# Whole-model kernel in direct Bass (embedding, attention, coupled FFN): revised semaphore waits on the Vector and Scalar engines

A Trainium2 kernel in raw Bass, reviewed for correctness before it was run.

## The reference

~~~python
import numpy as np
import jax
import jax.numpy as jnp
def _softmax(x, axis=-1):
    return jax.nn.softmax(x, axis=axis)
def _gelu(x):
    return jax.nn.gelu(x, approximate=True)
def _silu(x):
    return jax.nn.silu(x)
def _sigmoid(x):
    return jax.nn.sigmoid(x)
def _layernorm(x, axis=-1, eps=1e-05):
    m = jnp.mean(x, axis=axis, keepdims=True)
    v = jnp.var(x, axis=axis, keepdims=True)
    return (x - m) / jnp.sqrt(v + eps)
def _scatter_add(tgt, idx, src, axis=0):
    return tgt.at[idx].add(src)
def _segment_sum(src, seg, n):
    return jax.ops.segment_sum(src, seg, n)
kernel_name = 'mk_lm_tower_d1_tok_ids1024_r4_e623d8'
def setup_inputs(seed: int=0):
    np.random.seed(seed)
    _w = jnp.asarray
    def _rec_inputs():
        import jax
        import jax.numpy as jnp
        _rk = jax.random.key(seed)
        x = jax.random.randint(jax.random.fold_in(_rk, 1), (16, 128), 0, 30521, jnp.int32)
        mask_BS_i1_0 = jnp.where(jnp.ones((16, 128), dtype=bool), 1, 0).astype(jnp.int32)
        return (x, mask_BS_i1_0)
    x, mask_BS_i1_0 = _rec_inputs()
    def _L0_tok_setup():
        import jax, jax.numpy as jnp
        import numpy as np
        EPS = 1e-05
        key = jax.random.key(seed)
        ks = jax.random.split(key, 5)
        B, S, V, H, P, T = (32, 128, 30522, 256, 128, 2)
        input_ids = jax.random.randint(ks[0], (B, S), 0, V)
        token_type_ids = jax.random.randint(ks[1], (B, S), 0, T)
        token_W = jax.random.normal(ks[2], (V, H), dtype=jnp.float32)
        pos_W = jax.random.normal(ks[3], (P, H), dtype=jnp.float32)
        type_W = jax.random.normal(ks[4], (T, H), dtype=jnp.float32)
        ln_w = jnp.ones((H,), dtype=jnp.float32)
        ln_b = jnp.zeros((H,), dtype=jnp.float32)
        return {'input_ids': input_ids, 'token_type_ids': token_type_ids, 'token_W': token_W, 'pos_W': pos_W, 'type_W': type_W, 'ln_w': ln_w, 'ln_b': ln_b}
    _L0_tok_all = _L0_tok_setup()
    _L0_tok_in = {k: v for k, v in _L0_tok_all.items() if k in ('token_W', 'pos_W', 'type_W', 'ln_w', 'ln_b')}
    del _L0_tok_all
    def _L0_attn_setup():
        import jax, jax.numpy as jnp
        import numpy as np
        D_MODEL = 256
        N_HEADS = 16
        HEAD_D = D_MODEL // N_HEADS
        B, T = (4, 1024)
        ROPE_BASE = 10000.0
        def _rope(x):
            Bx, Tx, Dx = x.shape
            half = Dx // 2
            inv_freq = 1.0 / ROPE_BASE ** (jnp.arange(half, dtype=jnp.float32) / half)
            ang = jnp.arange(Tx, dtype=jnp.float32)[:, None] * inv_freq[None, :]
            cos, sin = (jnp.cos(ang), jnp.sin(ang))
            x1 = x[..., 0::2]
            x2 = x[..., 1::2]
            r1 = x1 * cos - x2 * sin
            r2 = x1 * sin + x2 * cos
            out = jnp.stack([r1, r2], axis=-1).reshape(Bx, Tx, Dx)
            return out
        key = jax.random.key(seed)
        k_x, k_q, k_k, k_v = jax.random.split(key, 4)
        x = jax.random.normal(k_x, (B, T, D_MODEL), dtype=jnp.float32)
        bound = np.sqrt(6.0 / (HEAD_D * N_HEADS))
        shp = (HEAD_D, HEAD_D, N_HEADS)
        w_q = jax.random.uniform(k_q, shp, jnp.float32, -bound, bound)
        w_k = jax.random.uniform(k_k, shp, jnp.float32, -bound, bound)
        w_v = jax.random.uniform(k_v, shp, jnp.float32, -bound, bound)
        return {'x': x, 'w_q': w_q, 'w_k': w_k, 'w_v': w_v}
    _L0_attn_all = _L0_attn_setup()
    _L0_attn_in = {k: v for k, v in _L0_attn_all.items() if k in ('w_q', 'w_k', 'w_v')}
    del _L0_attn_all
    def _L0_ffn_setup():
        import jax, jax.numpy as jnp
        import numpy as np
        B, S, DIM = (4, 1024, 256)
        BASE_COUPLING = 0.1
        NUM_CYCLES = 3
        def _gelu(x):
            return jax.nn.gelu(x, approximate=False)
        def _coupling_net(h, w1, b1, w2, b2, w3, b3, w4, b4):
            h = _gelu(h @ w1 + b1)
            h = _gelu(h @ w2 + b2)
            h = _gelu(h @ w3 + b3)
            return jax.nn.sigmoid(h @ w4 + b4)
        def _global_net(h, w1, b1, w2, b2, w3, b3):
            h = _gelu(h @ w1 + b1)
            h = _gelu(h @ w2 + b2)
            return jax.nn.sigmoid(h @ w3 + b3)
        def _twist(x):
            o_r, o_i, p_r, p_i = jnp.split(x, 4, axis=-1)
            return jnp.concatenate([p_r, -p_i, -o_r, o_i], axis=-1)
        key = jax.random.key(seed)
        ks = jax.random.split(key, 9)
        d = DIM
        def w(k, fan_in, fan_out):
            return jax.random.normal(k, (fan_in, fan_out), dtype=jnp.float32) / np.sqrt(fan_in).astype(np.float32)
        inp = {'x': jax.random.normal(ks[0], (B, S, d), dtype=jnp.float32)}
        cn_dims = [(d, d), (d, d // 2), (d // 2, d // 4), (d // 4, 1)]
        for i, (a, b) in enumerate(cn_dims):
            inp[f'cn_w{i + 1}'] = w(ks[1 + i], a, b)
            inp[f'cn_b{i + 1}'] = jnp.zeros((b,), dtype=jnp.float32)
        gc_dims = [(d, d // 2), (d // 2, d // 4), (d // 4, 1)]
        for i, (a, b) in enumerate(gc_dims):
            inp[f'gc_w{i + 1}'] = w(ks[5 + i], a, b)
            inp[f'gc_b{i + 1}'] = jnp.zeros((b,), dtype=jnp.float32)
        inp['adaptive_range'] = jnp.full((1,), 0.2, dtype=jnp.float32)
        return inp
    _L0_ffn_all = _L0_ffn_setup()
    _L0_ffn_in = {k: v for k, v in _L0_ffn_all.items() if k in ('cn_w1', 'cn_b1', 'cn_w2', 'cn_b2', 'cn_w3', 'cn_b3', 'cn_w4', 'cn_b4', 'gc_w1', 'gc_b1', 'gc_w2', 'gc_b2', 'gc_w3', 'gc_b3', 'adaptive_range')}
    del _L0_ffn_all
    return {'x': x, 'mask_BS_i1_0': mask_BS_i1_0, 'L0_tok_token_W': _L0_tok_in['token_W'], 'L0_tok_pos_W': _L0_tok_in['pos_W'], 'L0_tok_type_W': _L0_tok_in['type_W'], 'L0_tok_ln_w': _L0_tok_in['ln_w'], 'L0_tok_ln_b': _L0_tok_in['ln_b'], 'L0_attn_w_q': _L0_attn_in['w_q'], 'L0_attn_w_k': _L0_attn_in['w_k'], 'L0_attn_w_v': _L0_attn_in['w_v'], 'L0_ffn_cn_w1': _L0_ffn_in['cn_w1'], 'L0_ffn_cn_b1': _L0_ffn_in['cn_b1'], 'L0_ffn_cn_w2': _L0_ffn_in['cn_w2'], 'L0_ffn_cn_b2': _L0_ffn_in['cn_b2'], 'L0_ffn_cn_w3': _L0_ffn_in['cn_w3'], 'L0_ffn_cn_b3': _L0_ffn_in['cn_b3'], 'L0_ffn_cn_w4': _L0_ffn_in['cn_w4'], 'L0_ffn_cn_b4': _L0_ffn_in['cn_b4'], 'L0_ffn_gc_w1': _L0_ffn_in['gc_w1'], 'L0_ffn_gc_b1': _L0_ffn_in['gc_b1'], 'L0_ffn_gc_w2': _L0_ffn_in['gc_w2'], 'L0_ffn_gc_b2': _L0_ffn_in['gc_b2'], 'L0_ffn_gc_w3': _L0_ffn_in['gc_w3'], 'L0_ffn_gc_b3': _L0_ffn_in['gc_b3'], 'L0_ffn_adaptive_range': _L0_ffn_in['adaptive_range']}
def reference(x, mask_BS_i1_0, L0_tok_token_W, L0_tok_pos_W, L0_tok_type_W, L0_tok_ln_w, L0_tok_ln_b, L0_attn_w_q, L0_attn_w_k, L0_attn_w_v, L0_ffn_cn_w1, L0_ffn_cn_b1, L0_ffn_cn_w2, L0_ffn_cn_b2, L0_ffn_cn_w3, L0_ffn_cn_b3, L0_ffn_cn_w4, L0_ffn_cn_b4, L0_ffn_gc_w1, L0_ffn_gc_b1, L0_ffn_gc_w2, L0_ffn_gc_b2, L0_ffn_gc_w3, L0_ffn_gc_b3, L0_ffn_adaptive_range):
    import jax
    import jax.numpy as jnp
    def _L0_tok_ref(input_ids, token_type_ids, token_W, pos_W, type_W, ln_w, ln_b):
        import jax, jax.numpy as jnp
        import numpy as np
        EPS = 1e-05
        S = input_ids.shape[-1]
        te = token_W[input_ids]
        tte = type_W[token_type_ids]
        pe = pos_W[:S][None, :, :]
        e = te + tte + pe
        mean = jax.lax.stop_gradient(jnp.mean(e, axis=-1, keepdims=True))
        var = jax.lax.stop_gradient(jnp.var(e, axis=-1, keepdims=True))
        normalized = (e - mean) / jnp.sqrt(var + EPS)
        return normalized * ln_w + ln_b
    def _L0_attn_ref(x, w_q, w_k, w_v):
        import jax, jax.numpy as jnp
        import numpy as np
        D_MODEL = 256
        N_HEADS = 16
        HEAD_D = D_MODEL // N_HEADS
        B, T = (4, 1024)
        ROPE_BASE = 10000.0
        def _rope(x):
            Bx, Tx, Dx = x.shape
            half = Dx // 2
            inv_freq = 1.0 / ROPE_BASE ** (jnp.arange(half, dtype=jnp.float32) / half)
            ang = jnp.arange(Tx, dtype=jnp.float32)[:, None] * inv_freq[None, :]
            cos, sin = (jnp.cos(ang), jnp.sin(ang))
            x1 = x[..., 0::2]
            x2 = x[..., 1::2]
            r1 = x1 * cos - x2 * sin
            r2 = x1 * sin + x2 * cos
            out = jnp.stack([r1, r2], axis=-1).reshape(Bx, Tx, Dx)
            return out
        Bx, Tx, Dx = x.shape
        d = Dx // N_HEADS
        xh = x.reshape(Bx, Tx, d, N_HEADS)
        q = jnp.einsum('btqh,qdh->btdh', xh, w_q).reshape(Bx, Tx, Dx)
        k = jnp.einsum('btkh,kdh->btdh', xh, w_k).reshape(Bx, Tx, Dx)
        v = jnp.einsum('btvh,vdh->btdh', xh, w_v).reshape(Bx, Tx, Dx)
        q = _rope(q)
        k = _rope(k)
        gamma = 1.0 / jnp.sqrt(jnp.float32(Dx))
        scores = jnp.einsum('bqd,bkd->bqk', q, k) * gamma
        causal = jnp.tril(jnp.ones((Tx, Tx), dtype=bool))
        scores = jnp.where(causal[None], scores, -jnp.inf)
        attn = jax.nn.softmax(scores, axis=-1)
        y = jnp.einsum('bqt,btd->bqd', attn, v)
        return y
    def _L0_ffn_ref(x, cn_w1, cn_b1, cn_w2, cn_b2, cn_w3, cn_b3, cn_w4, cn_b4, gc_w1, gc_b1, gc_w2, gc_b2, gc_w3, gc_b3, adaptive_range):
        import jax, jax.numpy as jnp
        import numpy as np
        B, S, DIM = (4, 1024, 256)
        BASE_COUPLING = 0.1
        NUM_CYCLES = 3
        def _gelu(x):
            return jax.nn.gelu(x, approximate=False)
        def _coupling_net(h, w1, b1, w2, b2, w3, b3, w4, b4):
            h = _gelu(h @ w1 + b1)
            h = _gelu(h @ w2 + b2)
            h = _gelu(h @ w3 + b3)
            return jax.nn.sigmoid(h @ w4 + b4)
        def _global_net(h, w1, b1, w2, b2, w3, b3):
            h = _gelu(h @ w1 + b1)
            h = _gelu(h @ w2 + b2)
            return jax.nn.sigmoid(h @ w3 + b3)
        def _twist(x):
            o_r, o_i, p_r, p_i = jnp.split(x, 4, axis=-1)
            return jnp.concatenate([p_r, -p_i, -o_r, o_i], axis=-1)
        global_context = x.mean(axis=1, keepdims=True)
        gf = _global_net(global_context, gc_w1, gc_b1, gc_w2, gc_b2, gc_w3, gc_b3)
        out = x
        for _ in range(NUM_CYCLES):
            tf = _coupling_net(out, cn_w1, cn_b1, cn_w2, cn_b2, cn_w3, cn_b3, cn_w4, cn_b4)
            combined = 0.7 * gf + 0.3 * tf
            coupling = BASE_COUPLING + adaptive_range * (combined - 0.5) * 2.0
            out = out + coupling * _twist(out)
        return out
    h = _L0_tok_ref(x, mask_BS_i1_0, L0_tok_token_W, L0_tok_pos_W, L0_tok_type_W, L0_tok_ln_w, L0_tok_ln_b)
    h = h + _L0_attn_ref(_layernorm(h, axis=-1), L0_attn_w_q, L0_attn_w_k, L0_attn_w_v)
    h = h + _L0_ffn_ref(_layernorm(h, axis=-1), L0_ffn_cn_w1, L0_ffn_cn_b1, L0_ffn_cn_w2, L0_ffn_cn_b2, L0_ffn_cn_w3, L0_ffn_cn_b3, L0_ffn_cn_w4, L0_ffn_cn_b4, L0_ffn_gc_w1, L0_ffn_gc_b1, L0_ffn_gc_w2, L0_ffn_gc_b2, L0_ffn_gc_w3, L0_ffn_gc_b3, L0_ffn_adaptive_range)
    return h
_drawn_inputs = setup_inputs
def setup_inputs(seed=0):
    import zlib
    import numpy as np
    out = dict(_drawn_inputs(seed))
    spreads = {'L0_tok_ln_w': (1.0, 0.2),
     'L0_tok_ln_b': (0.0, 0.1),
     'L0_ffn_cn_b1': (0.0, 2.0),
     'L0_ffn_cn_b2': (0.0, 2.0),
     'L0_ffn_cn_b3': (0.0, 2.0),
     'L0_ffn_gc_b1': (0.0, 0.8),
     'L0_ffn_gc_b2': (0.0, 0.8)}
    factors = {'L0_attn_w_q': 8.0,
     'L0_attn_w_k': 8.0,
     'L0_ffn_cn_w1': 6.94,
     'L0_ffn_cn_w2': 5.918,
     'L0_ffn_cn_w3': 7.518,
     'L0_ffn_cn_w4': 6.514,
     'L0_ffn_gc_w1': 8.0,
     'L0_ffn_gc_w2': 8.0,
     'L0_ffn_gc_w3': 6.698}
    for name, (base, spread) in spreads.items():
        noise = np.random.default_rng([zlib.crc32(name.encode()), seed]).standard_normal(out[name].shape)
        drawn = base * np.exp(spread * noise) if base else spread * noise
        out[name] = jnp.asarray(drawn.astype(out[name].dtype))
    for name, factor in factors.items():
        out[name] = (out[name] * factor).astype(out[name].dtype)
    return out
~~~

## The kernel before

This version failed with a data race:

~~~text
RaceCondition: Single-core race (core 0)
WRITE(xf) without proper synchronization with prior op READ(xf) which is DVE instruction #397, but this WRITE is only synchronized with DVE instructions through #396.
Prior Instruction I-1429 : DVE TensorScalarPtr wait:S[mixed]>=1 out=[dt.float32@h_set:[[4096, 128], [1, 64]]] in=[dt.float32@xf_set+128:[[1024, 128], [1, 64]], dt.float32@cw_set+96:[[128, 128], [1, 1]], dt.float32@h_set:[[4096, 128], [1, 64]]] op0=AluOpType.mult reverse0=False op1=AluOpType.add reverse1=False apply_transpose=False is_tensor_scalar_addr=False is_scalar_tensor_tensor=True is_tensor_tensor_scan=False negate_second_output=False 
Current Instruction I-880 : ACT Activation wait:S[mixed]>=4 out=[dt.float32@xf_set:[[1024, 128], [1, 256]]] in=[dt.float32@h_set+1024:[[4096, 128], [1, 256]], dt.float32@x2m_set+4:[[16, 128], [1, 1]], dt.float32@x2r_set+4:[[16, 128], [1, 1]], 0] func=ActivationFunctionType.Identity 
~~~

~~~python
from contextlib import ExitStack
import numpy as np
import concourse.bass as bass
from concourse import mybir
ALU = mybir.AluOpType
ACT = mybir.ActivationFunctionType
F32 = mybir.dt.float32
I32 = mybir.dt.int32
AX = mybir.AxisListType
P = 128
NB = 16
D = 256
H = 16
HD = D // H
PAIRS = NB // 2
GROUPS = NB // 4
NG = 4 * P
CYCLES = 3
EPS = 1e-5
BASE_COUPLING = 0.1
SCORE_SCALE = 1.0 / 16.0
MASKED = -1e30
FIRST_PAIRS = 3
C_IDENT, C_COS, C_SIN, C_MASK, C_HEAD, C_SIGN = 0, P, 2 * P, 3 * P, 4 * P, 4 * P + H // 2
C_END = C_SIGN + 1
E_POS, E_TYPE0, E_TYPE1, E_LNW, E_LNB = 0, D, 2 * D, 3 * D, 4 * D
F_W1, F_W2, F_W3 = 0, 2 * D, 2 * D + 2 * P
F_G1, F_G2 = F_W3 + 64, F_W3 + 64 + 2 * P
F_W4, F_G3 = F_G2 + 64, F_G2 + 65
F_B1, F_B2, F_B3, F_B4 = F_G3 + 1, F_G3 + 3, F_G3 + 4, F_G3 + 5
F_GB1, F_GB2, F_GB3, F_AR = F_B4 + 1, F_B4 + 2, F_B4 + 3, F_B4 + 4
F_END = F_AR + 1
def tower(nc, ids, emb, consts, attn_w, ffn_w, token_w, out):
    ctx = ExitStack()
    with ctx:
        def sb(name, shape, dt=F32):
            return ctx.enter_context(nc.sbuf_tensor(name, shape, dt))
        def sem(name):
            return ctx.enter_context(nc.semaphore(name))
        ids_sb = sb("ids_sb", [P, 2 * NB], I32)
        emb_sb = sb("emb_sb", [P, 5 * D])
        con = sb("con", [P, C_END])
        aw = sb("aw", [P, 6, HD])
        fw = sb("fw", [P, F_END])
        typef = sb("typef", [P, NB])
        pos0 = sb("pos0", [P, D])
        tdiff = sb("tdiff", [P, D])
        wqkv = sb("wqkv", [P, 6, HD, H // 2])
        w1t = sb("w1t", [P, 2, D])
        w4w = sb("w4w", [64, P])
        g3w = sb("g3w", [64, P])
        half_b4 = sb("half_b4", [P, 1])
        half_gb3 = sb("half_gb3", [P, 1])
        ar03 = sb("ar03", [P, 1])
        ar07 = sb("ar07", [P, 1])
        neg_half = sb("neg_half", [P, 2])
        ones = sb("ones", [64, P])
        h = sb("h", [P, NB, D])
        x2m = sb("x2m", [P, NB])
        x2r = sb("x2r", [P, NB])
        st_e = sb("st_e", [P, 2, 6]); mv_e = sb("mv_e", [P, 2, 2]); ve_e = sb("ve_e", [P, 2]); rs_e = sb("rs_e", [P, 2])
        st_a = sb("st_a", [P, 2, 6]); mv_a = sb("mv_a", [P, 2, 2]); ve_a = sb("ve_a", [P, 2]); rs_a = sb("rs_a", [P, 2])
        st_f = sb("st_f", [P, 2, 6]); mv_f = sb("mv_f", [P, 2, 2]); ve_f = sb("ve_f", [P, 2]); rs_f = sb("rs_f", [P, 2])
        xn = sb("xn", [P, 2, 2, P])
        xT = sb("xT", [P, 2, 2, P])
        tcos = sb("tcos", [P, 2, 2, 2, P])
        tsin = sb("tsin", [P, 2, 2, 2, P])
        rot = sb("rot", [P, 2, 2, 2, P])
        v_sb = sb("v_sb", [P, 2, D])
        sc = sb("sc", [P, 2, P])
        nmax = sb("nmax", [P, 2])
        prob = sb("prob", [P, 2, P])
        psum_row = sb("psum_row", [P, 2])
        rinv = sb("rinv", [P, 2])
        probT = sb("probT", [P, 2, P])
        x2 = sb("x2", [P, 2, D])
        x2T = sb("x2T", [P, 2, 2, P])
        gsum = sb("gsum", [P, 2, NB])
        pre = sb("pre", [P, 2, NB * P])
        tw = sb("tw", [P, 2, NB * P])
        a1 = sb("a1", [P, 2, 2, NG])
        a2 = sb("a2", [P, 2, NG])
        a3 = sb("a3", [64, 2, NG])
        tz = sb("tz", [P, 2, NG])
        cpl = sb("cpl", [P, 2, 4, P])
        up = sb("up", [P, 2, NG])
        ut = sb("ut", [P, 2, NG])
        g1 = sb("g1", [P, NB]); g2 = sb("g2", [64, NB]); tg = sb("tg", [P, NB]); base = sb("base", [P, NB])
        tcol = sb("tcol", [P, CYCLES, NB])
        ccol = sb("ccol", [P, CYCLES, NB])
        cw = sb("cw", [P, 8, NB])
        xf = sb("xf", [P, 4, D])
        banks = [ctx.enter_context(nc.psum_tensor(f"bank{i}", [P, 512], F32)) for i in range(8)]
        tr_ps = banks[0][:, :].rearrange("p (j a t) -> p j a t", j=2, a=2)
        q_ps = banks[1][:, :].rearrange("p (a t) -> p a t", a=2)
        k_ps = banks[2][:, :].rearrange("p (a t) -> p a t", a=2)
        v_ps = banks[3][:, :].rearrange("p (j a i) -> p j a i", j=2, a=2)
        s_ps = banks[4][:, 0:2 * P].rearrange("p (j t) -> p j t", j=2)
        pt_ps = banks[4][:, 2 * P:4 * P].rearrange("p (j t) -> p j t", j=2)
        y_ps = banks[6][:, :].rearrange("p (j d) -> p j d", j=2)
        pre_ps = banks[5][:, :].rearrange("p (m t) -> p m t", m=2)
        tw_ps = banks[7][:, :].rearrange("p (m t) -> p m t", m=2)
        ident = con[:, C_IDENT:C_IDENT + P]
        cos_b = con[:, C_COS:C_COS + P].unsqueeze(1).broadcast_to([P, 4, P])
        sin_b = con[:, C_SIN:C_SIN + P].unsqueeze(1).broadcast_to([P, 4, P])
        mask = con[:, C_MASK:C_MASK + P]
        lnw = emb_sb[:, E_LNW:E_LNW + D]
        lnb = emb_sb[:, E_LNB:E_LNB + D]
        w1 = fw[:, F_W1:F_W1 + 2 * D].rearrange("p (k n) -> p k n", k=2)
        w2 = fw[:, F_W2:F_W2 + 2 * P].rearrange("p (k n) -> p k n", k=2)
        w3 = fw[:, F_W3:F_W3 + 64]
        gw1 = fw[:, F_G1:F_G1 + 2 * P].rearrange("p (k n) -> p k n", k=2)
        gw2 = fw[:, F_G2:F_G2 + 64]
        def w_attn(m, par):
            return wqkv[:, 2 * m + par, :, :].rearrange("p d i -> p (d i)")
        ids_in = sem("ids_in"); emb_in = sem("emb_in"); con_in = sem("con_in")
        aw_in = sem("aw_in"); fw_in = sem("fw_in"); out_done = sem("out_done")
        rows_in = [sem(f"rows_in{b}") for b in range(2 * FIRST_PAIRS)]
        rest_in = sem("rest_in")
        prep = sem("prep")
        prefilled = sem("prefilled")
        wqkv_ready = sem("wqkv_ready"); ffn_ready = sem("ffn_ready"); half_ready = sem("half_ready")
        e_stats = sem("e_stats"); e_mv = sem("e_mv"); e_var = sem("e_var"); e_rstd = sem("e_rstd")
        e_cent = sem("e_cent"); h0_ready = sem("h0_ready")
        a_stats = sem("a_stats"); a_mv = sem("a_mv"); a_var = sem("a_var"); a_rstd = sem("a_rstd")
        xn_ready = sem("xn_ready")
        xn_turned = sem("xn_turned"); xT_ready = sem("xT_ready")
        q_ready = sem("q_ready"); k_ready = sem("k_ready")
        q_parts = sem("q_parts"); k_parts = sem("k_parts"); rot_ready = sem("rot_ready")
        scored = sem("scored"); sc_ready = sem("sc_ready"); prob_ready = sem("prob_ready")
        prob_turned = sem("prob_turned"); probT_ready = sem("probT_ready")
        v_made = sem("v_made"); v_ready = sem("v_ready"); y_made = sem("y_made")
        rinv_ready = sem("rinv_ready"); h1_ready = sem("h1_ready")
        f_stats = sem("f_stats"); f_mv = sem("f_mv"); f_var = sem("f_var"); f_rstd = sem("f_rstd")
        x2_ready = sem("x2_ready"); x2_turned = sem("x2_turned"); x2T_ready = sem("x2T_ready")
        mean_ready = sem("mean_ready"); x2T_used = sem("x2T_used")
        pre_made = sem("pre_made"); tw_made = sem("tw_made")
        pre_out = sem("pre_out"); tw_out = sem("tw_out")
        g_mm = sem("g_mm"); g_act = sem("g_act"); base_ready = sem("base_ready")
        a1_ready = sem("a1_ready"); l2_made = sem("l2_made"); a2_ready = sem("a2_ready")
        l3_made = sem("l3_made"); a3_ready = sem("a3_ready"); l4_made = sem("l4_made")
        zcol_made = sem("zcol_made")
        tz_ready = sem("tz_ready"); tcol_ready = sem("tcol_ready")
        cpl_ready = sem("cpl_ready"); prod_ready = sem("prod_ready"); pre_new = sem("pre_new")
        tw_new = sem("tw_new"); small = sem("small"); xf_ready = sem("xf_ready")
        mixed = sem("mixed"); h_out = sem("h_out")
        def at_least(eng, s, v):
            if not (isinstance(v, int) and v <= 0):
                eng.wait_ge(s, v)
        def wait_alone(eng, s, v):
            v = v if isinstance(v, int) else eng.snap(v)
            eng.wait_ge(con_in, 16)
            eng.wait_ge(s, v)
        def phases(eng, body):
            body(-1, "E")
            body(0, "EX")
            body(1, "EXA")
            with eng.Fori(2, PAIRS - 1) as i:
                body(i, "EXAF")
            body(PAIRS - 1, "XAF")
            body(PAIRS, "AF")
            body(PAIRS + 1, "F")
        block = ctx.enter_context(nc.Block())
        @block.sync
        def _(sp):
            sp.dma_start(ids_sb[:, :], ids).then_inc(ids_in, 16)
            sp.dma_start(emb_sb[:, :], emb).then_inc(emb_in, 16)
            sp.dma_start(con[:, :], consts).then_inc(con_in, 16)
            sp.dma_start(aw[:, :, :], attn_w).then_inc(aw_in, 16)
            sp.dma_start(fw[:, :], ffn_w).then_inc(fw_in, 16)
            for g in range(GROUPS):
                sp.wait_ge(h_out, 4 * (g + 1))
                sp.dma_start(out[4 * g:4 * g + 4].rearrange("b t d -> t b d"),
                             h[:, 4 * g:4 * g + 4, :]).then_inc(out_done, 16)
            sp.wait_ge(out_done, 16 * GROUPS)
        @block.gpsimd
        def _(pool):
            def gather(b):
                pool.wait_ge(prefilled, b + 1)
                pool.indirect_dma_start(
                    out=h[:, b, :], out_offset=None, in_=token_w,
                    in_offset=bass.IndirectOffsetOnAxis(ap=ids_sb[:, b:b + 1], axis=0),
                    compute_op=ALU.add,
                ).then_inc(rows_in[b] if b < 2 * FIRST_PAIRS else rest_in, 16)
            pool.wait_ge(ids_in, 16)
            for b in range(4):
                gather(b)
            pool.wait_ge(prep, 5)
            def body(i, what):
                if "E" in what:
                    pool.wait_ge(e_var, i + 2)
                    at_least(pool, h0_ready, 2 * (i + 1))
                    pool.tensor_tensor(rs_e[:, :], ve_e[:, :], neg_half[:, :], ALU.pow).then_inc(e_rstd, 1)
                if "X" in what:
                    pool.wait_ge(q_parts, i + 1)
                    at_least(pool, scored, i)
                    pool.tensor_tensor(rot[:, 0, 0], tcos[:, 0, 0], tsin[:, 0, 1], ALU.subtract).then_inc(rot_ready, 1)
                    pool.tensor_tensor(rot[:, 0, 1], tcos[:, 0, 1], tsin[:, 0, 0], ALU.add).then_inc(rot_ready, 1)
                if "E" in what:
                    pool.wait_ge(a_var, i + 2)
                    at_least(pool, xn_ready, 2 * (i + 1))
                    pool.tensor_tensor(rs_a[:, :], ve_a[:, :], neg_half[:, :], ALU.pow).then_inc(a_rstd, 1)
                if "X" in what:
                    pool.wait_ge(k_parts, i + 1)
                    pool.tensor_tensor(rot[:, 1, 0], tcos[:, 1, 0], tsin[:, 1, 1], ALU.subtract).then_inc(rot_ready, 1)
                    pool.tensor_tensor(rot[:, 1, 1], tcos[:, 1, 1], tsin[:, 1, 0], ALU.add).then_inc(rot_ready, 1)
                if "A" in what:
                    pool.wait_ge(f_var, i)
                    at_least(pool, x2_ready, 2 * (i - 1))
                    pool.tensor_tensor(rs_f[:, :], ve_f[:, :], neg_half[:, :], ALU.pow).then_inc(f_rstd, 1)
                if isinstance(i, int) and i in (-1, 0):
                    for b in ((4, 5, 6, 7, 8, 9) if i < 0 else range(10, NB)):
                        gather(b)
            phases(pool, body)
        @block.tensor
        def _(pe):
            pe.wait_ge(con_in, 16)
            def body(i, what):
                if "A" in what:
                    pe.wait_ge(rot_ready, 4 * i)
                    at_least(pe, probT_ready, i - 1)
                    for j in range(2):
                        for par in range(2):
                            mm = pe.matmul(s_ps[:, j, :], rot[:, 0, par, j, :], rot[:, 1, par, j, :],
                                           start=(par == 0), stop=(par == 1))
                    mm.then_inc(scored, 1)
                if "X" in what:
                    pe.wait_ge(xn_ready, 2 * (i + 1))
                    at_least(pe, x2T_ready, i - 2)
                    for j in range(2):
                        for par in range(2):
                            mm = pe.transpose(tr_ps[:, j, par, :], xn[:, j, par, :], ident)
                    mm.then_inc(xn_turned, 1)
                if "A" in what:
                    pe.wait_ge(prob_ready, 2 * i)
                    for j in range(2):
                        mm = pe.transpose(pt_ps[:, j, :], prob[:, j, :], ident)
                    mm.then_inc(prob_turned, 1)
                if "X" in what:
                    pe.wait_ge(xT_ready, i + 1)
                    if isinstance(i, int) and i == 0:
                        pe.wait_ge(wqkv_ready, 1)
                    for m, (ps, used, made) in enumerate(((q_ps, q_parts, q_ready), (k_ps, k_parts, k_ready))):
                        at_least(pe, used, i)
                        for par in range(2):
                            mm = pe.matmul(ps[:, par, :], w_attn(m, par),
                                           xT[:, par, :, :].rearrange("p j t -> p (j t)"),
                                           start=True, stop=True)
                        mm.then_inc(made, 1)
                if "A" in what:
                    pe.wait_ge(probT_ready, i)
                    pe.wait_ge(v_ready, i)
                    at_least(pe, h1_ready, 2 * (i - 1))
                    for j in range(2):
                        mm = pe.matmul(y_ps[:, j, :], probT[:, j, :], v_sb[:, j, :], start=True, stop=True)
                    mm.then_inc(y_made, 1)
                if "X" in what:
                    at_least(pe, v_ready, i)
                    for j in range(2):
                        for par in range(2):
                            mm = pe.matmul(v_ps[:, j, par, :], xT[:, par, j, :], w_attn(2, par),
                                           start=True, stop=True)
                    mm.then_inc(v_made, 1)
                if "F" in what:
                    pe.wait_ge(x2_ready, 2 * (i - 1))
                    if "X" in what:
                        pe.wait_ge(xT_ready, i + 1)
                    else:
                        at_least(pe, x2T_ready, i - 2)
                    for j in range(2):
                        for a in range(2):
                            mm = pe.transpose(tr_ps[:, j, a, :], x2[:, j, a * P:(a + 1) * P], ident)
                    mm.then_inc(x2_turned, 1)
                    pe.wait_ge(x2T_ready, i - 1)
                    if isinstance(i, int) and i == 2 or not isinstance(i, int):
                        pe.wait_ge(ffn_ready, 4)
                    for w, ps, left, made in ((w1, pre_ps, pre_out, pre_made), (w1t, tw_ps, tw_out, tw_made)):
                        at_least(pe, left, i - 2)
                        for m in range(2):
                            for k in range(2):
                                mm = pe.matmul(ps[:, m, :], w[:, k, m * P:(m + 1) * P],
                                               x2T[:, k, :, :].rearrange("p j t -> p (j t)"),
                                               start=(k == 0), stop=(k == 1))
                        mm.then_inc(made, 1)
            phases(pe, body)
            pe.wait_ge(mean_ready, PAIRS)
            for k in range(2):
                mm = pe.matmul(banks[1][:, 0:NB], gw1[:, k, :], gsum[:, k, :], start=(k == 0), stop=(k == 1))
            mm.then_inc(g_mm, 1)
            pe.wait_ge(g_act, 1)
            pe.matmul(banks[2][0:64, 0:NB], gw2, g1[:, :], start=True, stop=True).then_inc(g_mm, 1)
            pe.wait_ge(g_act, 2)
            pe.matmul(banks[3][:, 0:NB], g3w[:, :], g2[:, :], start=True, stop=True).then_inc(g_mm, 1)
            pe.wait_ge(g_act, 3)
            items = CYCLES * GROUPS
            for n in range(items + 2):
                if n < items:
                    pe.wait_ge(a1_ready, n + 1)
                    at_least(pe, a2_ready, n - 1)
                    for k in range(2):
                        mm = pe.matmul(banks[n % 2][:, :], w2[:, k, :], a1[:, n % 2, k, :],
                                       start=(k == 0), stop=(k == 1))
                    mm.then_inc(l2_made, 1)
                if 1 <= n <= items:
                    pe.wait_ge(a2_ready, n)
                    at_least(pe, a3_ready, n - 2)
                    pe.matmul(banks[2 + (n - 1) % 2][0:64, :], w3, a2[:, (n - 1) % 2, :],
                              start=True, stop=True).then_inc(l3_made, 1)
                if n >= 2:
                    m = n - 2
                    pe.wait_ge(a3_ready, m + 1)
                    if m < items - GROUPS:
                        at_least(pe, tz_ready, m - 1)
                        pe.matmul(banks[4 + m % 2][:, :], w4w[:, :], a3[:, m % 2, :],
                                  start=True, stop=True).then_inc(l4_made, 1)
                    at_least(pe, tcol_ready, m - 1)
                    for j in range(4):
                        mm = pe.matmul(banks[6 + m % 2][:, j:j + 1], a3[:, m % 2, j * P:(j + 1) * P],
                                       fw[0:64, F_W4:F_W4 + 1], start=True, stop=True)
                    mm.then_inc(zcol_made, 1)
        @block.scalar
        def _(act):
            def body(i, what):
                if "X" in what:
                    act.wait_ge(xn_turned, i + 1)
                    at_least(act, v_made, i)
                    act.activation(xT[:, :, :, :], tr_ps.rearrange("p j a t -> p a j t"),
                                   ACT.Copy).then_inc(xT_ready, 1)
                if "A" in what:
                    for j in range(2):
                        act.wait_ge(sc_ready, 2 * (i - 1) + j + 1)
                        if j == 0:
                            at_least(act, prob_turned, i - 1)
                            at_least(act, rinv_ready, i - 1)
                        act.activation(prob[:, j, :], sc[:, j, :], ACT.Exp, bias=nmax[:, j:j + 1], scale=-1.0,
                                       accum_out=psum_row[:, j:j + 1]).then_inc(prob_ready, 1)
                    act.wait_ge(prob_turned, i)
                    at_least(act, y_made, i - 1)
                    act.activation(probT[:, :, :], pt_ps, ACT.Copy).then_inc(probT_ready, 1)
                if "X" in what:
                    act.wait_ge(v_made, i + 1)
                    at_least(act, y_made, i)
                    act.activation(v_sb[:, :, :].rearrange("p j (i a) -> p j a i", a=2), v_ps,
                                   ACT.Copy).then_inc(v_ready, 1)
                if "F" in what:
                    act.wait_ge(x2_turned, i - 1)
                    at_least(act, tw_made, i - 2)
                    at_least(act, mean_ready, i - 2)
                    act.activation(x2T[:, :, :, :], tr_ps.rearrange("p j a t -> p a j t"),
                                   ACT.Copy).then_inc(x2T_ready, 1)
                    act.wait_ge(pre_made, i - 1)
                    act.activation(pre[:, :, bass.ds((i - 2) * (2 * P), 2 * P)], pre_ps, ACT.Copy).then_inc(pre_out, 1)
                    act.wait_ge(tw_made, i - 1)
                    act.activation(tw[:, :, bass.ds((i - 2) * (2 * P), 2 * P)], tw_ps, ACT.Copy).then_inc(tw_out, 1)
            phases(act, body)
            act.wait_ge(fw_in, 16)
            act.wait_ge(half_ready, 2)
            act.wait_ge(g_mm, 1)
            act.activation(g1[:, :], banks[1][:, 0:NB], ACT.Gelu, bias=fw[:, F_GB1:F_GB1 + 1],
                           scale=1.0 / P).then_inc(g_act, 1)
            act.wait_ge(g_mm, 2)
            act.activation(g2[:, :], banks[2][0:64, 0:NB], ACT.Gelu,
                           bias=fw[0:64, F_GB2:F_GB2 + 1]).then_inc(g_act, 1)
            act.wait_ge(g_mm, 3)
            act.activation(tg[:, :], banks[3][:, 0:NB], ACT.Tanh, bias=half_gb3[:, :],
                           scale=0.5).then_inc(g_act, 1)
            items = CYCLES * GROUPS
            def first(n):
                g = n % GROUPS
                if n < GROUPS:
                    act.wait_ge(pre_out, 2 * (g + 1))
                else:
                    act.wait_ge(pre_new, n - GROUPS + 1)
                at_least(act, l2_made, n - 1)
                for k in range(2):
                    ins = act.activation(a1[:, n % 2, k, :], pre[:, k, g * NG:(g + 1) * NG], ACT.Gelu,
                                         bias=fw[:, F_B1 + k:F_B1 + k + 1])
                ins.then_inc(a1_ready, 1)
            def last(m):
                g = m % GROUPS
                if m < items - GROUPS:
                    act.wait_ge(l4_made, m + 1)
                    at_least(act, cpl_ready, m - 1)
                    act.activation(tz[:, m % 2, :], banks[4 + m % 2][:, :], ACT.Tanh, bias=half_b4[:, :],
                                   scale=0.5).then_inc(tz_ready, 1)
                act.wait_ge(zcol_made, m + 1)
                act.activation(tcol[:, m // GROUPS, 4 * g:4 * g + 4], banks[6 + m % 2][:, 0:4], ACT.Tanh,
                               bias=half_b4[:, :], scale=0.5).then_inc(tcol_ready, 1)
            first(0)
            for n in range(items + 2):
                if n + 1 < GROUPS:
                    first(n + 1)
                if n < items:
                    act.wait_ge(l2_made, n + 1)
                    at_least(act, l3_made, n - 1)
                    act.activation(a2[:, n % 2, :], banks[n % 2][:, :], ACT.Gelu,
                                   bias=fw[:, F_B2:F_B2 + 1]).then_inc(a2_ready, 1)
                if 1 <= n <= items:
                    act.wait_ge(l3_made, n)
                    at_least(act, zcol_made, n - 2)
                    act.activation(a3[:, (n - 1) % 2, :], banks[2 + (n - 1) % 2][0:64, :], ACT.Gelu,
                                   bias=fw[0:64, F_B3:F_B3 + 1]).then_inc(a3_ready, 1)
                if n >= 2:
                    last(n - 2)
                if GROUPS <= n + 1 < items:
                    first(n + 1)
                if n >= items - GROUPS + 2:
                    normalise = n - (items - GROUPS + 2)
                    g = normalise
                    at_least(act, mixed, 4 * g)
                    for j in range(4):
                        b = 4 * g + j
                        ins = act.activation(xf[:, j, :], h[:, b, :], ACT.Identity, bias=x2m[:, b:b + 1],
                                             scale=x2r[:, b:b + 1])
                    ins.then_inc(xf_ready, 1)
        @block.vector
        def _(dve):
            dve.memset(neg_half[:, :], -0.5).then_inc(prep, 1)
            dve.memset(ones[:, :], 1.0).then_inc(prep, 1)
            dve.wait_ge(ids_in, 16)
            dve.tensor_copy(typef[:, :], ids_sb[:, NB:2 * NB]).then_inc(prep, 1)
            dve.wait_ge(emb_in, 16)
            dve.tensor_tensor(pos0[:, :], emb_sb[:, E_POS:E_POS + D], emb_sb[:, E_TYPE0:E_TYPE0 + D],
                              ALU.add).then_inc(prep, 1)
            dve.tensor_tensor(tdiff[:, :], emb_sb[:, E_TYPE1:E_TYPE1 + D], emb_sb[:, E_TYPE0:E_TYPE0 + D],
                              ALU.subtract).then_inc(prep, 1)
            dve.wait_ge(prep, 5)
            for b in range(NB):
                dve.scalar_tensor_tensor(out=h[:, b, :], in0=tdiff[:, :], scalar=typef[:, b:b + 1],
                                         in1=pos0[:, :], op0=ALU.mult, op1=ALU.add).then_inc(prefilled, 1)
            dve.wait_ge(con_in, 16)
            dve.wait_ge(aw_in, 16)
            head = con[:, C_HEAD:C_HEAD + H // 2]
            dve.tensor_tensor(wqkv[:, :, :, :].rearrange("p m d i -> p (m d) i"),
                              aw[:, :, :].rearrange("p m d -> p (m d)").unsqueeze(2).broadcast_to([P, 6 * HD, H // 2]),
                              head.unsqueeze(1).broadcast_to([P, 6 * HD, H // 2]),
                              ALU.mult).then_inc(wqkv_ready, 1)
            dve.wait_ge(fw_in, 16)
            sign = con[:, C_SIGN:C_SIGN + 1]
            dve.tensor_scalar(w1t[:, 0, :], w1[:, 1, :], sign, None, ALU.mult).then_inc(ffn_ready, 1)
            dve.tensor_scalar(w1t[:, 1, :], w1[:, 0, :], sign, -1.0, ALU.mult, ALU.mult).then_inc(ffn_ready, 1)
            dve.tensor_scalar(w4w[:, :], ones[:, :], fw[0:64, F_W4:F_W4 + 1], None, ALU.mult).then_inc(ffn_ready, 1)
            dve.tensor_scalar(g3w[:, :], ones[:, :], fw[0:64, F_G3:F_G3 + 1], None, ALU.mult).then_inc(ffn_ready, 1)
            dve.tensor_scalar(half_b4[:, :], fw[:, F_B4:F_B4 + 1], 0.5, None, ALU.mult).then_inc(half_ready, 1)
            dve.tensor_scalar(half_gb3[:, :], fw[:, F_GB3:F_GB3 + 1], 0.5, None, ALU.mult).then_inc(half_ready, 1)
            dve.tensor_scalar(ar03[:, :], fw[:, F_AR:F_AR + 1], 0.3, None, ALU.mult).then_inc(prep, 1)
            dve.tensor_scalar(ar07[:, :], fw[:, F_AR:F_AR + 1], 0.7, None, ALU.mult).then_inc(prep, 1)
            def hrow(b):
                return h[:, bass.ds(b, 1), :].rearrange("p o d -> p (o d)")
            def layernorm_stats(rows, st, mv, ve, stats, mvs, var, done):
                for j in range(2):
                    dve.bn_stats(st[:, j, :], rows(j)).then_inc(stats, 1)
                for j in range(2):
                    wait_alone(dve, stats, 2 * done + j + 1)
                    dve.bn_aggr(mv[:, j, :], st[:, j, :]).then_inc(mvs, 1)
                dve.wait_ge(mvs, 2 * done + 2)
                dve.tensor_scalar(ve[:, :], mv[:, :, 1], EPS, None, ALU.add).then_inc(var, 1)
            def body(i, what):
                if "A" in what:
                    at_least(dve, prob_ready, 2 * (i - 1))
                    wait_alone(dve, scored, i)
                    for j in range(2):
                        dve.tensor_tensor_reduce(sc[:, j, :], s_ps[:, j, :], mask, -SCORE_SCALE, 3e38,
                                                 ALU.add, ALU.min, nmax[:, j:j + 1]).then_inc(sc_ready, 1)
                if "E" in what:
                    if isinstance(i, int):
                        for j in range(2):
                            dve.wait_ge(rows_in[2 * (i + 1) + j], 16)
                        if i == FIRST_PAIRS - 2:
                            dve.wait_ge(rest_in, 16 * (NB - 2 * FIRST_PAIRS))
                    rows = [hrow(2 * i + 2), hrow(2 * i + 3)]
                    layernorm_stats(lambda j: rows[j], st_e, mv_e, ve_e, e_stats, e_mv, e_var, i + 1)
                    for j in range(2):
                        dve.scalar_tensor_tensor(out=rows[j], in0=rows[j], scalar=mv_e[:, j, 0:1], in1=lnw,
                                                 op0=ALU.subtract, op1=ALU.mult).then_inc(e_cent, 1)
                if "X" in what:
                    dve.wait_ge(q_ready, i + 1)
                    at_least(dve, rot_ready, 4 * i)
                    q4 = banks[1][:, :].rearrange("p (c t) -> p c t", c=4)
                    dve.tensor_tensor(tcos[:, 0].rearrange("p a j t -> p (a j) t"), q4, cos_b, ALU.mult)
                    dve.tensor_tensor(tsin[:, 0].rearrange("p a j t -> p (a j) t"), q4, sin_b,
                                      ALU.mult).then_inc(q_parts, 1)
                if "E" in what:
                    dve.wait_ge(e_rstd, i + 2)
                    dve.wait_ge(e_cent, 2 * (i + 2))
                    for j in range(2):
                        dve.scalar_tensor_tensor(out=rows[j], in0=rows[j], scalar=rs_e[:, j:j + 1], in1=lnb,
                                                 op0=ALU.mult, op1=ALU.add).then_inc(h0_ready, 1)
                    wait_alone(dve, h0_ready, 2 * (i + 2))
                    layernorm_stats(lambda j: rows[j], st_a, mv_a, ve_a, a_stats, a_mv, a_var, i + 1)
                if "X" in what:
                    dve.wait_ge(k_ready, i + 1)
                    k4 = banks[2][:, :].rearrange("p (c t) -> p c t", c=4)
                    dve.tensor_tensor(tcos[:, 1].rearrange("p a j t -> p (a j) t"), k4, cos_b, ALU.mult)
                    dve.tensor_tensor(tsin[:, 1].rearrange("p a j t -> p (a j) t"), k4, sin_b,
                                      ALU.mult).then_inc(k_parts, 1)
                if "E" in what:
                    dve.wait_ge(a_rstd, i + 2)
                    at_least(dve, xn_turned, i + 1)
                    for j in range(2):
                        dve.tensor_scalar(xn[:, j, :, :], rows[j].rearrange("p (i a) -> p a i", a=2),
                                          mv_a[:, j, 0:1], rs_a[:, j:j + 1], ALU.subtract,
                                          ALU.mult).then_inc(xn_ready, 1)
                if "A" in what:
                    dve.wait_ge(prob_ready, 2 * i)
                    dve.reciprocal(rinv[:, :], psum_row[:, :]).then_inc(rinv_ready, 1)
                    dve.wait_ge(rinv_ready, i)
                    dve.wait_ge(y_made, i)
                    mine = [hrow(2 * i - 2), hrow(2 * i - 1)]
                    for j in range(2):
                        dve.scalar_tensor_tensor(out=mine[j], in0=y_ps[:, j, :], scalar=rinv[:, j:j + 1],
                                                 in1=mine[j], op0=ALU.mult, op1=ALU.add).then_inc(h1_ready, 1)
                    wait_alone(dve, h1_ready, 2 * i)
                    layernorm_stats(lambda j: mine[j], st_f, mv_f, ve_f, f_stats, f_mv, f_var, i - 1)
                if "F" in what:
                    dve.wait_ge(x2T_ready, i - 1)
                    dve.tensor_reduce(gsum[:, :, bass.ds(2 * i - 4, 2)], x2T[:, :, :, :], AX.X,
                                      ALU.add).then_inc(mean_ready, 1)
                if "A" in what:
                    dve.wait_ge(f_rstd, i)
                    if "F" in what:
                        dve.wait_ge(x2_turned, i - 1)
                    for j in range(2):
                        dve.tensor_scalar(x2[:, j, :], mine[j], mv_f[:, j, 0:1], rs_f[:, j:j + 1],
                                          ALU.subtract, ALU.mult).then_inc(x2_ready, 1)
                    dve.tensor_copy(x2r[:, bass.ds(2 * i - 2, 2)], rs_f[:, :])
                    dve.scalar_tensor_tensor(out=x2m[:, bass.ds(2 * i - 2, 2)], in0=mv_f[:, :, 0], scalar=-1.0,
                                             in1=rs_f[:, :], op0=ALU.mult, op1=ALU.mult).then_inc(small, 1)
            phases(dve, body)
            dve.wait_ge(g_act, 3)
            dve.wait_ge(prep, 7)
            dve.tensor_scalar(base[:, :], tg[:, :], ar07[:, :], BASE_COUPLING, ALU.mult,
                              ALU.add).then_inc(base_ready, 1)
            dve.wait_ge(base_ready, 1)
            updates = (CYCLES - 1) * GROUPS
            for n in range(updates):
                g, s = n % GROUPS, n % 2
                cols = slice(g * NG, (g + 1) * NG)
                full = n < GROUPS
                dve.wait_ge(tz_ready, n + 1)
                for j in range(4):
                    ins = dve.tensor_scalar(cpl[:, s, j, :], tz[:, s, j * P:(j + 1) * P], ar03[:, :],
                                            base[:, 4 * g + j:4 * g + j + 1], ALU.mult, ALU.add)
                ins.then_inc(cpl_ready, 1)
                dve.wait_ge(cpl_ready, n + 1)
                c = cpl[:, s].rearrange("p j t -> p (j t)").unsqueeze(1).broadcast_to([P, 2, NG])
                if full:
                    dve.wait_ge(tw_out, 2 * (g + 1))
                at_least(dve, pre_new, n)
                at_least(dve, tw_new, min(n, GROUPS))
                ins = dve.tensor_tensor(up[:, :, :], tw[:, :, cols], c, ALU.mult)
                ins.then_inc(prod_ready, 1)
                if full:
                    dve.tensor_tensor(ut[:, :, :], pre[:, :, cols], c, ALU.mult).then_inc(prod_ready, 1)
                dve.wait_ge(prod_ready, 2 * (n + 1) if full else GROUPS + n + 1)
                dve.wait_ge(a1_ready, n + 1)
                dve.tensor_tensor(pre[:, :, cols], pre[:, :, cols], up[:, :, :], ALU.add).then_inc(pre_new, 1)
                if full:
                    dve.tensor_tensor(tw[:, :, cols], tw[:, :, cols], ut[:, :, :], ALU.subtract).then_inc(tw_new, 1)
            steps = [PAIRS]
            def step(ins):
                ins.then_inc(small, 1)
                steps[0] += 1
                dve.wait_ge(small, steps[0])
            for g in range(GROUPS):
                cols = slice(4 * g, 4 * g + 4)
                dve.wait_ge(tcol_ready, updates + g + 1)
                step(dve.scalar_tensor_tensor(out=ccol[:, :, cols], in0=tcol[:, :, cols], scalar=ar03[:, :],
                                              in1=base[:, cols].unsqueeze(1).broadcast_to([P, CYCLES, 4]),
                                              op0=ALU.mult, op1=ALU.add))
                c1, c2, c3 = (ccol[:, k, cols] for k in range(CYCLES))
                c12, alpha2, beta2, c3b, c3a, alpha, beta, nbeta = (cw[:, k, cols] for k in range(8))
                step(dve.tensor_tensor(c12, c1, c2, ALU.mult))
                dve.tensor_scalar(alpha2, c12, -1.0, 1.0, ALU.mult, ALU.add).then_inc(small, 1)
                steps[0] += 1
                step(dve.tensor_tensor(beta2, c1, c2, ALU.add))
                dve.tensor_tensor(c3b, c3, beta2, ALU.mult).then_inc(small, 1)
                steps[0] += 1
                step(dve.tensor_tensor(c3a, c3, alpha2, ALU.mult))
                dve.tensor_tensor(alpha, alpha2, c3b, ALU.subtract).then_inc(small, 1)
                steps[0] += 1
                step(dve.tensor_tensor(beta, beta2, c3a, ALU.add))
                step(dve.tensor_scalar(nbeta, beta, -1.0, None, ALU.mult))
                dve.wait_ge(xf_ready, g + 1)
                for j in range(4):
                    b = 4 * g + j
                    dve.scalar_tensor_tensor(out=h[:, b, :], in0=xf[:, j, :], scalar=cw[:, 5, b:b + 1],
                                             in1=h[:, b, :], op0=ALU.mult, op1=ALU.add).then_inc(mixed, 1)
                for j in range(4):
                    b = 4 * g + j
                    dve.wait_ge(mixed, 4 * g + j + 1)
                    for o, i, col in ((0, 2, 6), (1, 3, 7), (2, 0, 7), (3, 1, 6)):
                        dst = h[:, b, o * 64:(o + 1) * 64]
                        ins = dve.scalar_tensor_tensor(out=dst, in0=xf[:, j, i * 64:(i + 1) * 64],
                                                       scalar=cw[:, col, b:b + 1], in1=dst,
                                                       op0=ALU.mult, op1=ALU.add)
                    ins.then_inc(h_out, 1)
def _constants():
    c = np.zeros((P, C_END), np.float32)
    c[:, C_IDENT:C_IDENT + P] = np.eye(P, dtype=np.float32)
    inv_freq = (np.float32(1.0) / np.float32(10000.0) ** (np.arange(P, dtype=np.float32) / np.float32(P)))
    angle = inv_freq.astype(np.float32)[:, None] * np.arange(P, dtype=np.float32)[None, :]
    c[:, C_COS:C_COS + P] = np.cos(angle)
    c[:, C_SIN:C_SIN + P] = np.sin(angle)
    c[:, C_MASK:C_MASK + P] = np.where(np.tril(np.ones((P, P), bool)), 0.0, MASKED)
    c[:, C_HEAD:C_HEAD + H // 2] = (np.arange(P)[:, None] % (H // 2)) == np.arange(H // 2)[None, :]
    c[:, C_SIGN] = np.where(np.arange(P) < 64, -1.0, 1.0)
    return c
def kernel(**inputs):
    import concourse.bacc as bacc
    from concourse.bass_utils import run_bass_kernel_spmd
    a = {k: np.asarray(v) for k, v in inputs.items()}
    ids = np.concatenate([a["x"].T, a["mask_BS_i1_0"].T], axis=1)
    def rows(v):
        return np.broadcast_to(v[None, :], (P, v.shape[0]))
    emb = np.concatenate([a["L0_tok_pos_W"], rows(a["L0_tok_type_W"][0]), rows(a["L0_tok_type_W"][1]),
                          rows(a["L0_tok_ln_w"]), rows(a["L0_tok_ln_b"])], axis=1)
    attn = np.stack([a["L0_attn_w_" + m].reshape(HD, HD, H // 2, 2).transpose(0, 2, 3, 1) for m in "qkv"], axis=2)
    attn = attn.reshape(P, 6, HD)
    f = np.zeros((P, F_END), np.float32)
    w1, w2, gw1 = a["L0_ffn_cn_w1"], a["L0_ffn_cn_w2"], a["L0_ffn_gc_w1"]
    for k in range(2):
        f[:, F_W1 + k * D:F_W1 + (k + 1) * D] = w1[k * P:(k + 1) * P]
        f[:, F_W2 + k * P:F_W2 + (k + 1) * P] = w2[k * P:(k + 1) * P]
        f[:, F_G1 + k * P:F_G1 + (k + 1) * P] = gw1[k * P:(k + 1) * P]
        f[:, F_B1 + k] = a["L0_ffn_cn_b1"][k * P:(k + 1) * P]
    f[:, F_W3:F_W3 + 64] = a["L0_ffn_cn_w3"]
    f[:, F_G2:F_G2 + 64] = a["L0_ffn_gc_w2"]
    f[0:64, F_W4] = a["L0_ffn_cn_w4"][:, 0]
    f[0:64, F_G3] = a["L0_ffn_gc_w3"][:, 0]
    f[:, F_B2] = a["L0_ffn_cn_b2"]
    f[0:64, F_B3] = a["L0_ffn_cn_b3"]
    f[:, F_B4] = a["L0_ffn_cn_b4"][0]
    f[:, F_GB1] = a["L0_ffn_gc_b1"]
    f[0:64, F_GB2] = a["L0_ffn_gc_b2"]
    f[:, F_GB3] = a["L0_ffn_gc_b3"][0]
    f[:, F_AR] = a["L0_ffn_adaptive_range"][0]
    arrays = {"ids": ids, "emb": emb, "consts": _constants(), "attn_w": attn, "ffn_w": f,
              "token_w": a["L0_tok_token_W"]}
    arrays = {k: np.ascontiguousarray(v) for k, v in arrays.items()}
    nc = bacc.Bacc("TRN2", target_bir_lowering=False, num_devices=1)
    args = [nc.dram_tensor(k, v.shape, mybir.dt.from_np(v.dtype), kind="ExternalInput").ap()
            for k, v in arrays.items()]
    out = nc.dram_tensor("out", (NB, P, D), F32, kind="ExternalOutput").ap()
    tower(nc, *args, out)
    r = run_bass_kernel_spmd(nc, [arrays], core_ids=[0])
    return r.results[0]["out"]
~~~

## The change

The kernel runs the whole tower on one core with hand-placed semaphores: token embedding and layernorm, 16-head causal attention with RoPE, then three coupling cycles folded into linear updates of `pre` and `tw` and one closed-form mix. The revision makes the Scalar engine hold back the next group's normalised rows in `xf` until the Vector engine has finished the previous group's output. It also builds the wait value inside `wait_alone` with `to_reg` instead of `snap`. The guard on `sc` reuse now goes through the same helper.

~~~diff
--- before.py
+++ after.py
@@ -147,9 +147,9 @@
         def at_least(eng, s, v):
             if not (isinstance(v, int) and v <= 0):
                 eng.wait_ge(s, v)
         def wait_alone(eng, s, v):
-            v = v if isinstance(v, int) else eng.snap(v)
+            v = v if isinstance(v, int) else eng.to_reg(v)
             eng.wait_ge(con_in, 16)
             eng.wait_ge(s, v)
         def phases(eng, body):
             body(-1, "E")
@@ -406,9 +406,9 @@
                     first(n + 1)
                 if n >= items - GROUPS + 2:
                     normalise = n - (items - GROUPS + 2)
                     g = normalise
-                    at_least(act, mixed, 4 * g)
+                    at_least(act, h_out, 4 * g)
                     for j in range(4):
                         b = 4 * g + j
                         ins = act.activation(xf[:, j, :], h[:, b, :], ACT.Identity, bias=x2m[:, b:b + 1],
                                              scale=x2r[:, b:b + 1])
@@ -456,9 +456,10 @@
                 dve.wait_ge(mvs, 2 * done + 2)
                 dve.tensor_scalar(ve[:, :], mv[:, :, 1], EPS, None, ALU.add).then_inc(var, 1)
             def body(i, what):
                 if "A" in what:
-                    at_least(dve, prob_ready, 2 * (i - 1))
+                    if not (isinstance(i, int) and i == 1):
+                        wait_alone(dve, prob_ready, 2 * (i - 1))
                     wait_alone(dve, scored, i)
                     for j in range(2):
                         dve.tensor_tensor_reduce(sc[:, j, :], s_ps[:, j, :], mask, -SCORE_SCALE, 3e38,
                                                  ALU.add, ALU.min, nmax[:, j:j + 1]).then_inc(sc_ready, 1)
~~~

## The check

The check is the build for the chip, then a run in the instruction-level simulator with its race detector on. The run must end, and the outputs must be finite and agree with the reference within bounds. The ways it can end:

A. it passes
B. a data race: two accesses to the same memory (SBUF, PSUM or DRAM) that nothing orders, a PSUM bank conflict among them
C. a semaphore race: a wait that different increments can meet, or an increment or clear that is not ordered with a wait and can change what the wait sees
D. deadlock or hang: instructions wait on each other for ever, whether the build finds the cycle, the simulator stops, or the run times out
E. NaN or inf turns up in an output or on the way
F. wrong values: finite, but they differ from the reference by more than the check allows
G. a read of memory that was never written or still holds another tile's data, or an access out of bounds
H. the build refuses the kernel: no space, an operand or instruction that the hardware rules do not allow, or a check of the builder such as low-precision accumulation
I. the chip stops the program with an error

## The review, before the run

**`xf` reuse (the reported race).** `xf` has one copy for four groups. ACT writes it; DVE reads it in four `mixed` operations and then sixteen quarter updates. The old wait covered only the `mixed` operations, and the report names the first quarter update as the unordered reader.

The new wait is `at_least(act, h_out, 4 * g)`. `ins.then_inc(h_out, 1)` sits in the `j` loop on the last of four quarter updates, so each group adds exactly 4. At g = 1, 2, 3 ACT waits for 4, 8, 12. Each value is reached only by the last reader of the previous group, and the report shows the detector crediting a wait with all earlier DVE instructions. In the other direction, DVE waits `xf_ready, g + 1`, which is incremented on the fourth activation.

**Deadlock from the later wait.** `items` is 12, so normalise g runs at n = 10 + g.
- At n = 10, `last(8)` brings `tcol_ready` to 9 and normalise 0 brings `xf_ready` to 1.
- DVE group 0 needs exactly `tcol_ready` 9 (`updates + g + 1`) and `xf_ready` 1, so `h_out` reaches 4 with no further help from ACT.
- At n = 11, `last(9)` precedes the wait for 4. Groups 2 and 3 repeat the pattern.
- The eight coupling updates need `tz_ready` up to 8, given by `last(0..7)`. There is no cycle.

**`h` in the tail.** ACT reads the blocks of group g before DVE overwrites them, ordered by `xf_ready`. DVE's quarter updates wait `mixed, 4 * g + j + 1` before reading `dst`. The SP store waits `h_out, 4 * (g + 1)`, and nothing writes those blocks afterwards. `h_out` has one incrementing engine and two waiting engines, so no other increment can satisfy a wait.

**`sc` reuse.** `prob_ready` counts 2 per pair, and the wait value is still `2 * (i - 1)`. The skip at integer i = 1 matches the old skip at value 0. Trips 2 to 6 use the register, and 7 and 8 use the constants 12 and 14. The extra `con_in` wait is already satisfied and cannot block.

**`to_reg`.** This is the place that deserves the least trust. The loop body now hands `wait_ge` a register for `scored`, `prob_ready`, the statistics counts, `h0_ready` and `h1_ready`. Each expression is built inside the `Fori` body and consumed at once, and nothing in the kernel rewrites the loop register. A stale value is therefore unlikely. The remaining doubt is whether the builder accepts the register there, and whether `bn_aggr` or `tensor_tensor_reduce` tolerates the resulting wait. Plain `wait_ge` calls already take loop expressions.

**Counts.** `small` receives 8 increments from the "A" bodies, matching `steps = [PAIRS]`. Every increment in the final loop advances `steps`, and `alpha`, `beta` and `nbeta` are covered by the last wait. Phase coverage is E for pairs 0–7, X 0–7, A 0–7 and F 0–7.

**Layouts and math.**
- The even/odd split puts `q*8+i` on partitions, matching the RoPE half index and `wqkv`.
- `w1t` signs match `_twist` applied to `[o_r, o_i, p_r, p_i]`.
- Twist squared is −1, so `tw -= c*pre` and the closed form for `alpha` and `beta` hold. The quarter map (2,β), (3,−β), (0,−β), (1,β) agrees.
- The coupling is 0.1 + ar(0.7 tg + 0.3 tt) with tanh of the half argument, as in `base` and `ar03`.

**NaN and reads.** `fw` is zero-filled, `tcol` is complete for all three cycles before `ccol` reads it, and masked scores stay finite at about 6e28. Each softmax row keeps its diagonal element.

**PSUM.** No bank is newly shared. `zcol` matmuls start fresh in separate columns and accumulate nothing. The PSUM skill page says `first_mm` clears bits and not data, so earlier columns survive. The earlier run had simulated all phases and most of the coupling loop before stopping.

**Numerics.** The arithmetic is fp32 throughout. The linear update of `pre` replaces recomputation with only rounding differences. The fidelity of `ACT.Gelu` against exact GELU is the main residue.

Chances: A 77%, B 4%, C 1%, D 3%, E 2%, F 6%, G 1%, H 5%, I 1%.
Forecast: A

## The result

The version passed the check.

## Why

**What had failed.** The earlier run stopped on one pair of accesses to `xf`. The writer reads `h_set+1024` and `x2m_set+4`, so it is the activation for block 4: g = 1, j = 0. The reader uses `xf_set+128`, `cw_set+96` and `h_set` with no offset. These are xf quarter 2 of slot 0, `cw` row 6 column 0 and h quarter 0, so it is the first quarter update of block 0. The old wait, `mixed >= 4 * g`, ended at the last of the four `mixed` operations, one instruction before that reader.

**The new order on `xf`.** ACT now waits `at_least(act, h_out, 4 * g)`. `ins.then_inc(h_out, 1)` stands after the inner quarter loop and inside the `j` loop, so a group adds exactly 4. Values 4, 8 and 12 are therefore met only by the last quarter update of groups 0, 1 and 2. In each block only the last of the four quarter updates increments. The other three rely on earlier DVE instructions being covered too, which the earlier report shows the detector granting ("synchronized with DVE instructions through #396").

Two slips would have broken it (not run). An increment on every quarter update would let ACT pass after block 0 alone, with slots 1 to 3 of `xf` still to be read. A wait of `4 * (g + 1)` would hold ACT for a group that itself waits on `xf_ready`.

**No cycle.** DVE group g waits `tcol_ready` at 9 + g and `xf_ready` at g + 1. On ACT, `last(8 + g)` comes before normalise g in the same trip, n = 10 + g. Group 0 meets no `h_out` wait, because `at_least` skips the integer 0. Each later normalise waits only on a group whose inputs ACT has already supplied. The eight updates before the tail need `tz_ready` up to 8 from `last(0)` to `last(7)` and `a1_ready` up to 8 from `first(0)` to `first(7)`, all earlier in ACT's order.

**`x2m` and `x2r`.** DVE writes these after the `x2_ready` increments, and ACT waits on neither `small` nor any semaphore of their own. They are still ordered. PE waits `mean_ready, PAIRS` before its `g_mm` matmuls, the eighth `mean_ready` comes from the F-only trip after the last such write, and ACT waits on `g_mm`.

**`sc` reuse and `wait_alone`.** The count is unchanged at `2 * (i - 1)`, two `prob_ready` per pair. The i = 1 trip is skipped, where the value would be 0. Trips 2 to 6 take a register and trips 7 and 8 the constants 12 and 14. The added `con_in` wait was met in the preamble by `dve.wait_ge(con_in, 16)`.

**What is not settled.** Three edits went in together. The printed report calls only for the `h_out` one, and the earlier version had reached the tail with `snap`. Whether `to_reg` or the new `prob_ready` form was needed is not run. The pass shows only that the builder and simulator accept both and that the results stay within bounds.

## On a chip

The pass does not show that the chip's Gelu, Tanh and Exp tables stay within the same bounds; the scalar-engine skill page says results are not fp32-exact and are built to a per-function error budget. Several waits, `h_out` among them, count an increment on the last of a run of DVE instructions as covering the earlier ones; the earlier report shows the detector accepting this, and nothing shown tests it on a chip. Nothing shown measures speed.

## The review in hindsight

The forecast was right. The deciding step counted `h_out` as four per group on the last reader and set normalise g against `last(8 + g)`, `tcol_ready` and `xf_ready`. That closed both the race and the deadlock the later wait could have made.

There are two small gaps. "Nothing in the kernel rewrites the loop register" is loose, since `Fori` must advance it each trip. The sound part of the argument is that each value is built inside the body and used at once.

The review also passed over `x2m` and `x2r`, which ACT reads without any wait on `small`. They are ordered through the `mean_ready` to `g_mm` chain, and again by the `pre_new` waits in `first`, which come before normalise 0; both could have been read from the code.

## What to carry to other kernels

When one engine refills a single-copy buffer, wait on the last reader of the old contents, not on the first pass over them. In this kernel a semaphore one stage too early was enough for the race report. After moving such a wait later, walk both engines trip by trip with real counts, and check that the holder already has everything it needs from the waiter. Also place the increment in its loop exactly, since one level of indentation changes how many increments a group gives.
